# A change to a kernel

A Trainium2 kernel in Tile. Each change is traced through the code before it is run; then its result is given, and at the end why.

## The inputs

From the reference program:

~~~python
kernel_name = 'mk_sandwich_d2_jaxref_r8_917bb6'
~~~

The reference program's inputs, by name, type and shape:

~~~text
L0_attn_x: float32 [2, 1024, 256]
L0_attn_wq_codes: float32 [256, 2048]
L0_attn_wq_scales: float32 [8, 2048]
L0_attn_bq: float32 [2048]
L0_attn_wk_codes: float32 [256, 2048]
L0_attn_wk_scales: float32 [8, 2048]
L0_attn_bk: float32 [2048]
L0_attn_wv_codes: float32 [256, 2048]
L0_attn_wv_scales: float32 [8, 2048]
L0_attn_bv: float32 [2048]
L0_attn_wo_codes: float32 [2048, 256]
L0_attn_wo_scales: float32 [64, 256]
L0_attn_bo: float32 [256]
L0_ffn_gate_w: float32 [704, 256]
L0_ffn_up_w: float32 [704, 256]
L0_ffn_down_w: float32 [256, 704]
L0_ffn_gate_s: float32 [704]
L0_ffn_up_s: float32 [704]
L0_ffn_down_s: float32 [256]
L1_attn_w_attn: float32 [256, 768]
L1_attn_b_attn: float32 [768]
L1_attn_w_proj: float32 [256, 256]
L1_attn_b_proj: float32 [256]
L1_ffn_gate_w: float32 [16, 256]
L1_ffn_Wg: float32 [16, 256, 128]
L1_ffn_Wu: float32 [16, 256, 128]
L1_ffn_Wd: float32 [16, 128, 256]
L1_ffn_sWg: float32 [256, 256]
L1_ffn_sWu: float32 [256, 256]
L1_ffn_sWd: float32 [256, 256]
~~~

## The kernel

This version passes the check below. Parts that the changes do not touch are left out, as marked.

~~~python
import heapq
import math
from contextlib import ExitStack, nullcontext
import concourse.bass as bass
import concourse.tile as tile
from concourse import mybir
from concourse.masks import make_identity
F32 = mybir.dt.float32
F16 = mybir.dt.float16
BF16 = mybir.dt.bfloat16
I32 = mybir.dt.int32
AF = mybir.ActivationFunctionType
ALU = mybir.AluOpType
AX = mybir.AxisListType
PSUM = bass.MemoryType.PSUM
DRAM = bass.MemoryType.DRAM
P = 128
B, T, D = 2, 1024, 256
NT = T // P
H0, HD0 = 16, 128
INTER = 704
NI = 6
H1, HD1 = 16, 16
E, IM, TOPK = 16, 128, 8
NE = E + 2
EPS = 1e-5
NEG = -1.0e30
SC0 = 1.0 / math.sqrt(HD0)
L0_LAG = 3
WARM = 11
L1Q_BUFS = 3
XR = 2
OT_BUFS = 2
KV_POOL = (0, 0.0, 0.72)
OT_HURRY = 667
OUT_LAG = 1
FF_H = 6
M_T = 3
MS = 128.0
PAD = 224
L1_LEAD = 7
SHIFT_LAG = 2
AV_LAG = 2
L0_DVE = ((0.0, 0.1), (0.0, 0.1), (0, 0.1))
HURRY = 75
LIST = True
LN_HURRY = 580
PRE = (28, 2.61, 134, 3.67)
FFN_W = 44
LN_B = (80, 87, 84, 88, 109, 119, 119, 123)
L1_W = (51, 60)
FFN_AT = (16, 0.55)
FFN1_AT = (248, 0.65)
QKV_AT = (35, 0.9)
L1_AT = (109, 173)
L1_RATE = (0.9, 1.5)
LAST = 6
EW_AT = (262, 253, 251, 256, 262, 259, 311, 295)
R_AT = (255, 258, 258, 260)
MOE_AT = (291, 0.95)
X3_AT = (241, 247, 223, 249)
FIN_LAG = (2, 2, 2)
MOE_LAG = 6
MUL_DVE = 0.5
C_L1 = 1.35
C_FFN = (18.21, 2.02)
C_QKV = (1.64, 13.95, 2.49)
C_ST = (6.66, 4.34)
C_X3 = 13.09
C_ROUTE = (9.53, 5.07, 19.39, 4.63)
C_COST = (1.9, 0.35)
WS1 = 16.0
SC1 = 0.5
WSM = 64.0
class Net:
    def __init__(self, tc, args, stop="x4"):
        self.tc, self.nc = tc, tc.nc
        self.__dict__.update(args)
        self.stop = stop
    def rstd(self, var, eps, w):
        nc, sp = self.nc, self.small
        n = var.shape[-1]
        v = sp.tile([P, NT], F32, name="rs_v")[:, :n]
        nc.vector.tensor_scalar(v, var, eps, None, op0=ALU.add)
        y = sp.tile([P, NT], F32, name="rs_y")[:, :n]
        nc.vector.tensor_scalar(y.bitcast(I32), v.bitcast(I32), -0.5, 0x5F3759DF, op0=ALU.mult, op1=ALU.add)
        t = sp.tile([P, NT], F32, name="rs_t")[:, :n]
        for _ in range(3):
            nc.vector.scalar_tensor_tensor(t, y, -0.5, y, op0=ALU.mult, op1=ALU.mult)
            nc.vector.tensor_mul(t, t, v)
            nc.vector.scalar_tensor_tensor(y, t, 1.5, y, op0=ALU.add, op1=ALU.mult)
        return y
    def stats(self, src, n):
        nc, sp = self.nc, self.small
        mv = sp.tile([P, 4, 2], F32, name="ln_mv")
        for i in range(n):
            st = sp.tile([P, 6], F32, name="ln_st")
            nc.vector.bn_stats(st, src(i))
            nc.vector.bn_aggr(mv[:, i, :], st)
        r = self.rstd(mv[:, :n, 1], EPS, n)
        return mv, r
    def after(self, n, f):
        self.later.append([n, f])
    def tick(self):
        todo = [x for x in self.later if x[0] <= 0]
        self.later = [x for x in self.later if x[0] > 0]
        for x in self.later:
            x[0] -= 1
        for _, f in todo:
            f()
    def flush(self):
        while self.later:
            self.tick()
    def rows(self, ap, t0, n):
        return ap[t0 * P : (t0 + n) * P, :].rearrange("(t p) d -> p t d", p=P)
    def ln_hl(self, x, xn):
        mv, r = self.stats(lambda i: x[:, i, :], 2)
        for j in range(2):
            self.nc.vector.tensor_scalar(xn[:, j, :], x[:, j, :], mv[:, j, 0:1], r[:, j : j + 1],
                                         op0=ALU.subtract, op1=ALU.mult)
        hl = self.work.tile([P, 4 * D], F16, name="ln_hl", bufs=2)
        self.split(hl, xn, self.nc.gpsimd)
        return hl
    def ln_T(self, layer, b, t0, hl):
        if t0 % 4 == 0:
            self.xT[layer, b, t0 // 4] = self.new_xT(layer, b, t0 // 4)
        self.stored.add(("T", layer, b, t0))
        return self.transpose(self.xT[layer, b, t0 // 4], t0 % 4, hl)
    def get_xT(self, layer, b, t0, n=4):
        for t in range(t0, t0 + n, 2):
            assert ("T", layer, b, t) in self.stored, (layer, b, t)
        return self.xT[layer, b, t0 // 4]
    def ln_load(self, layer, b, t0):
        st = []
        def load():
            assert layer == 0 or (layer, b, t0) in self.stored
            x = self.new_y()
            with self.gate():
                self.nc.sync.dma_start(x, self.rows(self.x[layer, b, t0 // 4], t0 % 4, 2))
            st.append(self.ln_hl(x, x))
        return [load, lambda: self.ln_T(layer, b, t0, st.pop())]
    def ln_start(self, xs):
        nc = self.nc
        with self.tc.high_priority():
            mv = self.small.tile([P, NT, 2], F32, name="ln_mv8", bufs=1)
            for i in range(NT):
                st = self.small.tile([P, 6], F32, name="ln_st")
# ... lines 148 to 150 left out
            nb = self.small.tile([P, NT], F32, name="ln_nb", bufs=1)
            ready = nc.vector.scalar_tensor_tensor(nb, mv[:, :, 0], -1.0, r, op0=ALU.mult, op1=ALU.mult)
            for i in range(0, NT, 2):
# ... lines 154 to 156 left out
                for j in range(2):
# ... lines 158 to 160 left out
                    else:
                        nc.scalar.activation(x[:, j, :], x[:, j, :], AF.Identity, scale=r[:, i + j : i + j + 1],
                                             bias=nb[:, i + j : i + j + 1])
                hl = self.new_hl()[:, : 4 * D]
                self.split(hl, x, nc.gpsimd if i < 4 else nc.vector)
                self.mark = self.transpose(xT, i % 4, hl)
        return ready
    def new_xT(self, *key):
        if key == (3, 1, 1):
            assert self.moe_n >= 32
        a = key[0] in (0, 3) and key != (3, 1, 0)
        t = self.work.tile([P, 4, 4, P], F16, name="xa" if a else "xb", bufs=2)
        return t
    def split(self, hl, x, eng):
        hl = hl.rearrange("p (t a d) -> p t a d", t=2, a=2)
        self.nc.scalar.copy(hl[:, :, 0, :], x)
        eng.tensor_sub(hl[:, :, 1, :], x, hl[:, :, 0, :])
    def transpose(self, xT, i, hl):
        return self.nc.sync.dma_start_transpose(out=xT[:, i : i + 2, :, :].rearrange("p t f q -> p (t f) q"), in_=hl)
    def gate(self):
        return self.tc.issue_after(self.mark.ins) if self.mark else nullcontext()
    def new_y(self):
        return self.work.tile([P, 2, D], F32, name="y", bufs=3)
    def new_e1(self):
        self.n_e1 += 1
        if self.n_e1 % 4 < 2:
            return self.e1x[:, self.n_e1 % 4]
        return self.work.tile([P, 2, 512], F32, name="e1", bufs=2)
    def new_e(self):
        return self.work.tile([P, T], F32, name="e", bufs=3)
    def new_hl(self):
        return self.work.tile([P, 2 * T], F16, name="hl", bufs=4)
    def ln_add(self, layer, b, t0, y):
        with self.tc.high_priority(offset=LN_HURRY):
            self._ln_add(layer, b, t0, y)
    def _ln_add(self, layer, b, t0, y):
        nc, half, o = self.nc, t0 // 4, t0 % 4
        x = self.work.tile([P, 2, D], F32, name="xr", bufs=XR)
        with self.gate():
            nc.sync.dma_start(x, self.rows(self.x[layer, b, half], o, 2))
        mv, r = self.stats(lambda i: y[:, i, :], 2)
        for j in range(2):
# ... lines 203 to 206 left out
        if layer < 3:
            if o == 0:
                self.x[layer + 1, b, half] = self.dram.tile([4 * P, D], F32, name="x_d", bufs=12)
            nc.sync.dma_start(self.rows(self.x[layer + 1, b, half], o, 2), y)
            self.stored.add((layer + 1, b, t0))
            if layer < 2 or b == 1:
# ... lines 213 to 215 left out
    def split_w(self, dst_hi, dst_lo, src, scale):
        nc = self.nc
        nc.scalar.activation(dst_hi, src, AF.Copy, scale=scale)
        nc.vector.scalar_tensor_tensor(dst_lo, src, scale, dst_hi, op0=ALU.mult, op1=ALU.subtract)
    def setup(self, ctx):
        nc, tc = self.nc, self.tc
        self.const = ctx.enter_context(tc.tile_pool(name="const", bufs=1))
        self.small = ctx.enter_context(tc.tile_pool(name="small", bufs=4))
        self.work = ctx.enter_context(tc.tile_pool(name="work", bufs=1))
        self.dram = ctx.enter_context(tc.tile_pool(name="dram", bufs=2, space=DRAM))
        self.pss = ctx.enter_context(tc.tile_pool(name="pss", bufs=2, space=PSUM))
        self.psa = ctx.enter_context(tc.tile_pool(name="psa", bufs=2, space=PSUM))
        self.psp = ctx.enter_context(tc.tile_pool(name="psp", bufs=2, space=PSUM))
        c = self.const
        c.tile([P, PAD // 4], F32, name="pad")
        self.ident_f = c.tile([P, P], F32, name="ident32")
        make_identity(nc, self.ident_f)
        self.zero = c.tile([P, 8 * 33], BF16, name="zero")
# ... lines 234 to 240 left out
        self.x0 = [self.new_y() for _ in range(3)] + [self.work.tile([P, 2, D], F32, name="xr", bufs=XR)]
        for i, x in enumerate(self.x0):
            self.nc.sync.dma_start(x, self.rows(self.x_in[0], 2 * i, 2))
        self.mark = None
    def presplit(self):
        nc = self.nc
        self.pre = {}
        todo = []
        for name, src, scale in (("wa", self.wa_in, WS1), ("eg", self.eg_in, WSM),
                                 ("eu", self.eu_in, WSM), ("ed", self.ed_in, WSM)):
            n, part = src.shape[1], ("eg", "eu").index(name) if name in ("eg", "eu") else None
            if name == "eu":
                d = self.pre["ew"]
            elif name == "eg":
                d = self.pre["ew"] = self.dram.tile([P, NE, 2, 2, D], F16, name="pre_ew", bufs=1)
            else:
                d = self.pre[name] = self.dram.tile([P, 2, n], F16, name="pre_" + name, bufs=1)
            for c in range(0, n, 512):
                def f(t, d=d, c=c, scale=scale, part=part):
                    hl = self.work.tile([P, 1024], F16, name="hl_w")
                    if part is None:
                        v = hl.rearrange("p (a f) -> p a f", a=2)
                        self.split_w(v[:, 0, :], v[:, 1, :], t, scale)
                        nc.sync.dma_start(d[:, :, c : c + 512], v)
                    else:
                        v = hl.rearrange("p (e a f) -> p e a f", e=2, a=2)
                        self.split_w(v[:, :, 0, :], v[:, :, 1, :], t.rearrange("p (e f) -> p e f", e=2), scale)
                        nc.sync.dma_start(d[:, c // D : c // D + 2, part, :, :].rearrange("p e a f -> p e (a f)"),
                                          hl.rearrange("p (e x) -> p e x", e=2))
                todo.append((src[:, c : c + 512], f))
        return self.staged(todo[:3]), self.staged(todo[3:])
    def staged(self, todo):
        prev = []
        def step(src, f):
            if len(prev) == 2 or (prev and f is None):
                t, g = prev.pop(0)
                g(t)
            if f:
                t = self.work.tile(list(src.shape), F32, name="stage", tag="st", bufs=2)
                self.nc.sync.dma_start(t, src)
                prev.append((t, f))
        return [lambda x=x: step(*x) for x in todo + [(None, None)] * 2]
    def l0_setup(self):
        nc, c = self.nc, self.const
        self.bqkv = c.tile([P, 3, H0], F32, name="bqkv")
        nc.sync.dma_start(self.bqkv, self.bqkv_in)
        nc.vector.tensor_scalar(self.bqkv[:, 0, :], self.bqkv[:, 0, :], SC0, None, op0=ALU.mult)
        self.bv16 = c.tile([P, 2, H0], F16, name="bv16")
        nc.vector.tensor_copy(self.bv16[:, 0, :], self.bqkv[:, 2, :])
        nc.vector.tensor_sub(self.bv16[:, 1, :], self.bqkv[:, 2, :], self.bv16[:, 0, :])
        self.bo_bc = c.tile([P, D], F32, name="bo_bc")
        sel = self.work.tile([32, 4, 256], BF16, name="sel", tag="l1_q", bufs=L1Q_BUFS)
        self.sel = sel
        nc.gpsimd.memset(sel, 0.0)
        s = self.work.tile([8, 256], F32, name="sel_f", tag="v1", bufs=2)
# ... lines 296 to 299 left out
        sb = self.work.tile([8, 256], BF16, name="sel_b", tag="v1", bufs=2)
# ... lines 301 to 303 left out
        ss = self.work.tile([32, H0 // 2, 256], F32, name="w_s", tag="PT", bufs=3)
        nc.sync.dma_start(ss, self.w_scales.rearrange("g r f -> r g f"))
        self.w_b = self.work.tile([32, H0 // 2, 256], BF16, name="w_b", tag="l1_q", bufs=L1Q_BUFS)
# ... lines 307 to 309 left out
        self.bo_row = self.work.tile([1, D], F32, name="bo_row", tag="l1_yT32", bufs=2)
        nc.sync.dma_start(self.bo_row, self.bo.unsqueeze(0))
    def small_loads(self):
        nc, c = self.nc, self.const
        self.bqk = c.tile([P, 4], F32, name="bqk")
        nc.sync.dma_start(self.bqk, self.ba[0 : 2 * D].rearrange("(m p) -> p m", p=P))
        self.l1_bv = c.tile([P, 2], F32, name="l1_bv")
        nc.sync.dma_start(self.l1_bv, self.ba[2 * D : 3 * D].rearrange("(m p) -> p m", p=P))
        self.bp_row = c.tile([1, D], F32, name="bp_row")
        nc.sync.dma_start(self.bp_row, self.bp.unsqueeze(0))
        return self.ffn_scales()
    def l0_dequant(self, dst, codes, sc, n):
        nc = self.nc
        ps = self.psa.tile([P, 512], F32, name="psy", bufs=1)
        for k in range(2):
            nc.tensor.matmul(ps[:, 256 * k : 256 * k + 256], self.sel[:, n, k * P : (k + 1) * P],
                             sc, start=True, stop=True)
        nc.vector.tensor_mul(dst, codes, ps.rearrange("p (k f) -> p k f", k=2))
    def l0_weights(self, pair):
        nc, w = self.nc, self.work
        t = self.wq[0, pair] = w.tile([P, 3, 2, 256], BF16, name="wr", bufs=2)
        cs = w.tile([P, 2, 4, 256], F32, name="w_c", bufs=2)
        sb = self.w_b[:, pair, :]
        nc.sync.dma_start(cs, self.w_codes[pair].rearrange("k p n f -> p k n f"))
        d = self.wd[pair] = self.dram.tile([P, 4, 512], BF16, name="w_d", bufs=8)
        def kqv(n):
            self.l0_dequant(t[:, n, :, :], cs[:, :, n, :], sb, n)
            if n == 2:
                with self.gate():
                    nc.sync.dma_start(d[:, 0:3, :], t.rearrange("p n k f -> p n (k f)"))
        def o():
            t = self.wo[0, pair] = w.tile([P, 2, D], BF16, name="wo", bufs=2)
            self.l0_dequant(t, cs[:, :, 3, :], sb, 3)
            with self.gate():
                nc.sync.dma_start(d[:, 3, :], t.rearrange("p k f -> p (k f)"))
        def bias():
            ps = self.psp.tile([P, 512], F32, name="psp")
            for h2 in range(2):
                for j in range(2):
                    nc.tensor.matmul(ps[0:1, 0:D], self.bv16[:, j, 2 * pair + h2 : 2 * pair + h2 + 1], self.wo[0, pair][:, h2, :],
                                     start=(h2 == 0 and j == 0), stop=(h2 == 1 and j == 1))
            nc.vector.tensor_add(self.bo_row, self.bo_row, ps[0:1, 0:D])
        return [lambda n=n: kqv(n) for n in range(3)] + [o, bias]
    def l0_reload(self, ps, pair):
        w, d = self.work, self.wd[pair]
        t = self.wq[ps, pair] = w.tile([P, 3, 2, 256], BF16, name="wr", bufs=2)
        n = slice(0, 3) if ps == 2 else slice(1, 2)
        self.nc.sync.dma_start(t[:, n, :, :].rearrange("p n k f -> p n (k f)"), d[:, n, :])
    def l0_reload_o(self, ps, pair):
        t = self.wo[ps, pair] = self.work.tile([P, 2, D], BF16, name="wo", bufs=2)
        self.nc.sync.dma_start(t.rearrange("p k f -> p (k f)"), self.wd[pair][:, 3, :])
    def l0_bias(self):
        nc = self.nc
        d = self.dram.tile([1, D], F32, name="bo_d", bufs=1)
        nc.sync.dma_start(d, self.bo_row)
        nc.sync.dma_start(self.bo_bc, d.to_broadcast([P, D]))
    def l0_qk(self, st, which, c):
        nc = self.nc
        h = st["h"]
        w, hs = st["w"], slice((h % 2) * P, (h % 2) * P + P)
        bias = self.bqkv[:, which, h : h + 1]
        dst, sl = (st["q"], slice(0, 512)) if which == 0 else (st["k"], slice(c * 512, c * 512 + 512))
        ps = self.psp.tile([P, 512], F32, name="psp")
        for kt in range(2):
            for j in range(2):
                nc.tensor.matmul(ps, w()[:, 1 - which, kt, hs], self.xT[0, st["b"], c][:, :, 2 * j + kt, :],
                                 start=(kt == 0 and j == 0), stop=(kt == 1 and j == 1))
        if which == 0 and self.by_pool(2):
# ... lines 378 to 390 left out
    def by_pool(self, n):
        share = KV_POOL[n]
        k = self.count[n] = self.count.get(n, 0) + 1
        return int((k + 1) * share) > int(k * share)
    def scaled(self, hi, lo, ps, scale=None, bias=None):
        t = self.work.tile([P, 512], F32, name="qk32", tag="ot", bufs=OT_BUFS)
        if bias is None:
            self.nc.scalar.activation(t, ps, AF.Copy, scale=scale)
        else:
            self.nc.scalar.activation(t, ps, AF.Identity, bias=bias, scale=scale)
        if len(hi.shape) == 3:
            t = t.rearrange("p (t f) -> p t f", t=4)
        self.nc.vector.tensor_copy(hi, t)
        self.nc.gpsimd.tensor_sub(lo, t, hi)
    def l0_v(self, st, t4):
# ... lines 406 to 408 left out
        ps = self.psp.tile([P, 512], F32, name="psp")
# ... lines 410 to 425 left out
    def new_kv(self, which):
        return self.work.tile([P, 2, T], F16, name=which, bufs=2)
    def kv_store(self, st, which):
        d = self.kv[which, st["b"], st["h"]] = self.dram.tile([P, 2 * T], F16, name=which + "_d", bufs=H0)
        src = st[which] if which == "k" else st[which + "_t"]
        with self.gate():
            self.nc.sync.dma_start(d, src.rearrange("p a t -> p (a t)"))
    def kv_load(self, st, which):
        t = self.new_kv(which)
        with self.gate():
            self.nc.sync.dma_start(t.rearrange("p a t -> p (a t)"), self.kv[which, st["b"], st["h"]])
        self.set_kv(st, which, t)
    def set_kv(self, st, which, t):
        st[which] = t if which == "k" else t.rearrange("p a (t f) -> p a t f", t=8)
        st[which + "_t"] = t
    def l0_soft(self, st, qt):
        nc = self.nc
        q, k = st["q"], st["k"]
        ps = self.pss.tile([P, T], F32, name="pss")
# ... lines 445 to 450 left out
        with self.tc.high_priority(offset=HURRY):
            nm = self.small.tile([P, 1], F32, name="nm")
            nc.vector.reduce_max(nm, ps, axis=AX.X, negate=True)
            e = st["e", qt] = self.new_e()
            nc.scalar.activation(e, ps, AF.Exp, bias=nm, accum_out=st["sum"][:, qt : qt + 1])
    def numer(self, hl, e, hi_dve, lo_dve):
        nc = self.nc
        if hi_dve:
            nc.vector.tensor_copy(hl[:, 0, :], e)
        else:
            nc.scalar.copy(hl[:, 0, :], e)
        (nc.vector if lo_dve else nc.gpsimd).tensor_sub(hl[:, 1, :], e, hl[:, 0, :])
    def l0_split(self, st, qt, s):
        nc = self.nc
        e = st.pop(("e", qt))
        hl = self.new_hl().rearrange("p (a k) -> p a k", a=2)
        hi, lo = L0_DVE[min(s // 64, 2)]
        self.numer(hl, e, int((s + 1) * hi) > int(s * hi), int((s + 1) * lo) > int(s * lo))
        qq = (qt % 2) * P
        if qt % 2 == 0:
            st["PT"].append(self.work.tile([P, 16, 256], F16, name="PT", bufs=3))
        self.mark = nc.sync.dma_start_transpose(out=st["PT"][qt // 2][:, :, qq : qq + P], in_=hl.rearrange("p a k -> p (a k)"))
        if qt == 3:
            r = st["r"] = self.small.tile([P, 4], F32, name="r")
            nc.vector.reciprocal(r, st["sum"])
    def l0_av(self, st, a, part):
        nc = self.nc
        c, part = a // 2, a % 2 * 2 + part
        if c == 0 and part == 0:
            st["ps"] = self.psa.tile([P, 512], F32, name="psa", bufs=1)
# ... lines 481 to 486 left out
        if part == 3 and c == 1:
            OT = st["OT"] = self.work.tile([P, 2, 512], F16, name="OT", bufs=1)
            with self.tc.high_priority(offset=OT_HURRY):
                self.scaled(OT[:, 0, :], OT[:, 1, :], st["ps"], 1.0 / 16)
    def l0_out(self, st, t2):
        nc = self.nc
        OT, h = st["OT"], st["h"]
        if h == 0 and t2 == 0:
            self.l0_y[st["half"]] = self.work.tile([P, 4, D], F32, name="acc", bufs=2)
        acc = self.l0_y[st["half"]]
        ps = self.psp.tile([P, 512], F32, name="psp")
        for i in range(2):
# ... lines 499 to 502 left out
        for i in range(2):
# ... lines 504 to 506 left out
            if h == 0:
                nc.vector.tensor_scalar(ys, pv, r, None, op0=ALU.mult)
            else:
                nc.vector.scalar_tensor_tensor(ys, pv, r, ys, op0=ALU.mult, op1=ALU.add)
        if st["end"]:
            ys = acc[:, 2 * t2 : 2 * t2 + 2, :]
            y = self.new_y()
            nc.vector.scalar_tensor_tensor(y, ys, 16.0, self.bo_bc.unsqueeze(1).to_broadcast([P, 2, D]),
                                           op0=ALU.mult, op1=ALU.add)
            self.ln_add(0, st["b"], 4 * st["half"] + 2 * t2, y)
    def l0_attn(self, filler, between):
        heads, n, g0 = [], 256, H0 - LAST
        for p, b, half, hs in ((0, 0, 0, range(H0)), (1, 0, 1, range(H0)), (2, 1, 0, range(g0)), (2, 1, 0, range(g0, H0)),
                               (2, 1, 1, range(H0 - 2, H0)), (3, 1, 1, range(g0, H0 - 2))):
            for h in hs:
                heads.append(dict(p=p, b=b, h=h, half=half, PT=[], end=False, keep=p == 0 or g0 <= h < H0 - 2,
                                  w=lambda p=p, h=h: self.wq[p, h // 2]))
                if p == 2 and h < g0:
                    heads.append(dict(heads[-1], half=1, PT=[]))
            if h >= H0 - 2 or p == 3:
                heads[-1]["end"] = True
# ... lines 528 to 530 left out
        def on(s, f):
            jobs.setdefault(s, []).append(f)
        def tiles(st, *names):
            for x in names:
                if x == "q":
                    st["q"] = self.work.tile([P, 2, 512], F16, name="q", bufs=2)
                else:
                    self.set_kv(st, x, self.new_kv(x))
        deq = {}
        def weights(pair):
            with self.gate():
                deq[pair] = self.l0_weights(pair)
        def reload(ps, pair):
            with self.gate():
                self.l0_reload(ps, pair)
        def reload_o(ps, pair):
            with self.gate():
                self.l0_reload_o(ps, pair)
        for j, st in enumerate(heads):
            p, h, half, s = st["p"], st["h"], st["half"], 4 * j
            if p % 2 == 1:
                on(s - (5 if h == H0 - 1 else 2), lambda st=st: (tiles(st, "q"), self.l0_qk(st, 0, 1)))
                on(s - 4, lambda st=st: self.kv_load(st, "k"))
                on(s + 2, lambda st=st: self.kv_load(st, "v"))
            elif half == 0:
                on(s - 4, lambda st=st: (tiles(st, "k"), self.l0_qk(st, 1, 0)))
                on(s - 3, lambda st=st: self.l0_qk(st, 1, 1))
# ... lines 558 to 560 left out
            else:
                first = heads[j - (1 if h < g0 else 2)]
                on(s - 2, lambda st=st, h0=first: (tiles(st, "q"), self.set_kv(st, "k", h0["k_t"]), self.l0_qk(st, 0, 1)))
                on(s + 3, lambda st=st, h0=first: self.set_kv(st, "v", h0["v_t"]))
            if h % 2 == 0 and (p != 2 or half == 0):
                g = h // 2
                if p == 0:
# ... lines 568 to 581 left out
        ps = self.psp.tile([P, 512], F32, name="psp")
# ... lines 583 to 585 left out
        for s in range(-4, n + 3 + L0_LAG + 4):
            if 0 <= s < n:
                st, qt = heads[s // 4], s % 4
                if qt == 0:
                    st["sum"] = self.small.tile([P, 4], F32, name="sum")
# ... lines 591 to 606 left out
            for f in todo + [lambda: between(s, 1)]:
                f()
            if av and a % 4 == 3:
                out_todo = [None] * OUT_LAG + [lambda t2=t2, st=heads[a // 4]: self.l0_out(st, t2) for t2 in range(2)]
        assert not jobs, jobs
    def ffn_weights(self):
        nc, w, c = self.nc, self.work, self.const
        ff = w.tile([P, 4 * INTER + NI * D], BF16, name="ff")
        self.fg = ff[:, : 2 * INTER].rearrange("p (k i) -> p k i", k=2)
        self.fu = ff[:, 2 * INTER : 4 * INTER].rearrange("p (k i) -> p k i", k=2)
        self.fd = ff[:, 4 * INTER :].rearrange("p (n d) -> p n d", n=NI)
        todo = []
        def cast(dst, src):
            todo.append((src, lambda t: nc.gpsimd.tensor_copy(dst, t)))
        for src, dst in ((self.fgT, self.fg), (self.fuT, self.fu)):
            for k in range(2):
                for i in range(2):
                    sl = slice(i * INTER // 2, (i + 1) * INTER // 2)
                    cast(dst[:, k, sl], src[k * P : (k + 1) * P, sl])
        for i in range(0, 4, 2):
            cast(self.fd[:, i : i + 2, :], self.fdT[i * P : (i + 2) * P, :].rearrange("(i p) d -> p i d", p=P))
        cast(self.fd[:, 4, :], self.fdT[4 * P : 5 * P, :])
        cast(self.fd[:64, 5, :], self.fdT[5 * P :, :])
        return self.staged(todo)
    def ffn_scales(self):
        nc, c = self.nc, self.const
        gsu = c.tile([P, 2, NI], F32, name="gsu")
        gs, us = (gsu[:, i, :] for i in range(2))
        for src, dst in ((self.gate_s, gs), (self.up_s, us)):
            nc.sync.dma_start(dst[:, 0:5], src[0 : 5 * P].rearrange("(k p) -> p k", p=P))
            nc.sync.dma_start(dst[0:64, 5:6], src[5 * P : INTER].unsqueeze(1))
        self.ds_bc = c.tile([P, D], F32, name="ds_bc")
        nc.sync.dma_start(self.ds_bc, self.down_s.unsqueeze(0).to_broadcast([P, D]))
        def work():
            self.gh = c.tile([P, NI], F32, name="gh")
            self.gu = c.tile([P, NI], F32, name="gu")
            for rows, cols in ((P, slice(0, 5)), (64, slice(5, 6))):
                nc.vector.tensor_scalar(self.gh[:rows, cols], gs[:rows, cols], 0.5, None, op0=ALU.mult)
                nc.vector.scalar_tensor_tensor(self.gu[:rows, cols], gs[:rows, cols], 8.0, us[:rows, cols],
                                               op0=ALU.mult, op1=ALU.mult)
            nc.vector.tensor_scalar(self.ds_bc, self.ds_bc, 1.0 / 16, None, op0=ALU.mult)
        return work
    def ffn(self, b, half):
        nc, w = self.nc, self.work
        st = {}
        def gu(c, i):
            h = st["h", c, i] = w.tile([P, 2, 256], F16, name="ff_h", bufs=FF_H)
            rows = P if i < 5 else 64
            sl = slice(c * 2, c * 2 + 2)
            xT = self.get_xT(1, b, 4 * half + 2 * c, 2)
            isl = slice(i * P, i * P + rows)
            ps = self.psp.tile([P, 512], F32, name="psp")
            for o, wt in ((0, self.fg), (256, self.fu)):
                for kt in range(2):
                    for j in range(2):
                        nc.tensor.matmul(ps[:rows, o : o + 256], wt[:, kt, isl], xT[:, sl, 2 * j + kt, :],
                                         start=(kt == 0 and j == 0), stop=(kt == 1 and j == 1))
            pg, pu = ps[:rows, 0:256], ps[:rows, 256:512]
            th = w.tile([P, 256], F32, name="ff_t", bufs=M_T)[:rows]
            nc.scalar.activation(th, pg, AF.Tanh, scale=self.gh[:rows, i : i + 1])
            nc.vector.scalar_tensor_tensor(th, th, 1.0, pg, op0=ALU.add, op1=ALU.mult)
            nc.vector.scalar_tensor_tensor(th, pu, self.gu[:rows, i : i + 1], th, op0=ALU.mult, op1=ALU.mult)
            nc.scalar.copy(h[:rows, 0, :], th)
            nc.gpsimd.tensor_sub(h[:rows, 1, :], th, h[:rows, 0, :])
        def down(c):
            ps = self.psp.tile([P, 512], F32, name="psp")
            for t in range(2):
                for i in range(NI):
                    rows = P if i < 5 else 64
                    for j in range(2):
                        nc.tensor.matmul(ps[:, 256 * t : 256 * t + 256],
                                         st["h", c, i][:rows, j, t * P : (t + 1) * P], self.fd[:rows, i, :],
                                         start=(i == 0 and j == 0), stop=(i == NI - 1 and j == 1))
            pv = ps.rearrange("p (t f) -> p t f", t=2)
            y = self.new_y()
            nc.vector.tensor_mul(y, pv, self.ds_bc.unsqueeze(1).to_broadcast([P, 2, D]))
            self.ln_add(1, b, 4 * half + 2 * c, y)
        todo = [lambda i=i: gu(0, i) for i in range(NI)]
        todo += [lambda: None, lambda: down(0)]
        todo += [lambda i=i: gu(1, i) for i in range(NI)]
        return todo + [lambda: None, lambda: None, lambda: down(1)]
    def l1_weights(self):
        nc, p, c = self.nc, self.work, self.const
        w = p.tile([P, 2 * 2 * 4 * D], F16, name="w16", tag="w_c", bufs=2)
        wa = w[:, : 4 * 3 * D].rearrange("p (a f) -> p a f", a=2)
        self.wa16 = wa.rearrange("p a (k f) -> p a k f", k=2)
        self.wp32 = w[:, 4 * 3 * D :].bitcast(F32).rearrange("p (k f) -> p k f", k=2)
        nc.sync.dma_start(wa, self.pre["wa"])
        nc.sync.dma_start(self.wp32, self.wp_in.rearrange("p (k f) -> p k f", k=2))
        bqk = self.bqk
        nc.vector.tensor_scalar(bqk, bqk, SC1, None, op0=ALU.mult)
        m = self.work.tile([P, P], F32, name="mask_f", tag="y", bufs=3)
        nc.gpsimd.memset(m, 0.0)
        nc.gpsimd.affine_select(out=m, in_=m, pattern=[[-1, P]], compare_op=ALU.is_ge, fill=NEG,
                                base=0, channel_multiplier=1)
        self.mask = c.tile([P, P], BF16, name="mask")
        nc.vector.tensor_copy(self.mask, m)
        self.ident = c.tile([P, P], BF16, name="ident")
        nc.vector.tensor_copy(self.ident, self.ident_f)
    def l1_bias(self):
        nc, c = self.nc, self.const
        self.e1x = self.work.tile([P, 2, 2, 512], F32, name="e1x", tag="w_c", bufs=2)
        ps = self.psp.tile([P, 512], F32, name="psp")
        for k in range(2):
            nc.tensor.matmul(ps[0:1, 0:D], self.l1_bv[:, k : k + 1], self.wp32[:, k, :], start=(k == 0), stop=(k == 1))
        row = self.bp_row
        nc.vector.tensor_add(row, row, ps[0:1, 0:D])
        d = self.dram.tile([1, D], F32, name="bp_d", bufs=1)
        nc.sync.dma_start(d, row)
        self.bp_bc = c.tile([P, D], F32, name="bp_bc")
        nc.sync.dma_start(self.bp_bc, d.to_broadcast([P, D]))
    def l1_kd(self):
        nc = self.nc
        one = self.work.tile([8, 512], F16, name="l1_one", tag="y", bufs=3)
        nc.gpsimd.memset(one, MS)
        self.k_d1 = [self.dram.tile([2, 50, 4, 512], F16, name="l1_kd", bufs=4) for _ in range(4)]
        for d in self.k_d1:
            for g in range(2):
                nc.sync.dma_start(d[g, 48:50, :, :].rearrange("r j t -> (r j) t"), one)
        self.n_kd = 0
    def l1_qkv(self, b, m):
        nc, p = self.nc, self.work
        st = {}
        def qk(which, c):
            n = "qk"[which]
            sq = p.tile([P, 2, 512], F16, name="l1_sq", tag="hl_w", bufs=1)
            st[n, c] = p.tile([P, 4, 512], F16, name="l1_" + n, bufs=(L1Q_BUFS, 4)[which])
# ... lines 734 to 736 left out
            else:
                d = self.dram.tile([2, 50, 4, 512], F16, name="l1_qd", bufs=4)
            ps = self.psp.tile([P, 512], F32, name="psp")
# ... lines 740 to 753 left out
        def vv(t4):
            if t4 == 0:
                st["v"] = p.tile([P, 8, 8, 17], F32, name="v1", bufs=2)
                nc.gpsimd.memset(st["v"][:, :, :, 16:17], 1.0)
            ps = self.psp.tile([P, 512], F32, name="psp")
# ... lines 759 to 774 left out
    def l1_attn(self, b, m, st, yT):
        nc, p = self.nc, self.work
        nms, live, acc, ot = {}, {}, {}, {}
        def peak(i, j, c):
            t, w = i // 2, min((i + 1) * P - 512 * c, 512)
            ps = self.pss.tile([P, T], F32, name="pss")
# ... lines 781 to 788 left out
            with self.tc.high_priority(offset=HURRY):
                if t not in nms:
                    nms[t] = self.small.tile([P, 2, 2, 4, 2], F32, name="l1_nm", bufs=3)
                pv = ps.rearrange("p (g k) -> p g k", g=2)[:, :, :w]
                nc.vector.reduce_max(nms[t][:, i % 2, :, j, c], pv, axis=AX.X)
        def shift(t):
            nm = nms.pop(t).rearrange("p i g j c -> p (i g) j c")
            with self.tc.high_priority(offset=HURRY):
                if t < 2:
                    mx = nm[:, :, :, 0]
                else:
                    mx = self.small.tile([P, 4, 4], F32, name="l1_mx", bufs=2)
                    nc.vector.tensor_max(mx, nm[:, :, :, 0], nm[:, :, :, 1])
                sh = self.small.tile([P, 4, 2, 4], F16, name="l1_sh", bufs=2)
                nc.vector.tensor_scalar(sh[:, :, 0, :], mx, -1.0 / MS, None, op0=ALU.mult)
                nc.vector.scalar_tensor_tensor(sh[:, :, 1, :], mx, -1.0 / MS, sh[:, :, 0, :], op0=ALU.mult, op1=ALU.subtract)
            self.after(SHIFT_LAG, lambda: shift_rows(t, sh))
        def shift_rows(t, sh):
            with self.tc.high_priority(offset=HURRY):
                pt = self.psp.tile([P, 512], F32, name="psp")
                for i in range(2):
                    nc.tensor.matmul(pt[:16, i * P : (i + 1) * P], sh[:, 2 * i : 2 * i + 2, :, :].rearrange("p g a j -> p (g a j)"),
                                     self.ident, start=True, stop=True)
                sT = self.small.tile([16, 256], F16, name="l1_sT", bufs=2)
                nc.scalar.copy(sT, pt[:16, :256])
                for g in range(2):
                    nc.sync.dma_start(st["q", t // 2][64 * g + 48 : 64 * g + 50, :, (t % 2) * 256 : (t % 2 + 1) * 256],
                                      sT[8 * g : 8 * g + 8, :])
        def soft(t, j, r):
            ps = self.pss.tile([P, T], F32, name="pss")
# ... lines 819 to 836 left out
        def av(t, j, r):
            es = [live.pop((t, j + d, r)) for d in range(2)]
            if r == 0:
                acc[t] = self.psa.tile([P, 512], F32, name="psy", bufs=1)[:, :256]
# ... lines 841 to 849 left out
            if r == t:
                o = ot[t, j // 2] = p.tile([P, 256], F32, name="l1_o", bufs=2)
# ... lines 852 to 854 left out
        def rows(t):
            os = [ot.pop((t, x)) for x in range(2)]
            pt = self.psp.tile([P, 512], F32, name="psp")
# ... lines 858 to 861 left out
            r = self.small.tile([P, 2, 8], F32, name="l1_r", bufs=2)
            nc.vector.reciprocal(r, pv[:, :, :, 16])
            y = p.tile([P, 2, 2, 4, 16], F32, name="l1_y", bufs=1)
# ... lines 865 to 869 left out
        def cols(t, y):
            pt = self.psp.tile([P, 512], F32, name="psp")
            for i in range(2):
                nc.tensor.transpose(pt[:, i * P : (i + 1) * P], y[:, i, :, :, :].rearrange("p g j d -> p (g j d)"), self.ident_f)
            yT[b, t, m] = p.tile([P, 256], F32, name="l1_yT32", bufs=2)
            nc.scalar.copy(yT[b, t, m], pt[:, :256])
            if m == 1:
                self.after(FIN_LAG[2], lambda: self.l1_proj(b, t, [yT.pop((b, t, x)) for x in range(2)]))
        return peak, shift, soft, av
    def l1_proj(self, b, t, yT):
        nc = self.nc
        pp = self.psp.tile([P, 512], F32, name="psp")
        for i in range(2):
            for kt in range(2):
                nc.tensor.matmul(pp[:, D * i : D * i + D], yT[kt][:, i * P : (i + 1) * P], self.wp32[:, kt, :],
                                 start=(kt == 0), stop=(kt == 1))
        y = self.new_y()
        nc.vector.tensor_add(y, pp.rearrange("p (t f) -> p t f", t=2), self.bp_bc.unsqueeze(1).to_broadcast([P, 2, D]))
        self.ln_add(2, b, 2 * t, y)
    def l1_plan(self):
        plan = []
        for b in range(B):
            for half in range(2):
                peaks, softs, need = [], [], {}
                for t in (2 * half, 2 * half + 1):
                    for m in range(2):
                        for i in (2 * t, 2 * t + 1):
                            peaks += [(m, 0, (i, j, c)) for c in range(half + 1) for j in range(4)]
                        need[t, m] = len(peaks)
                        softs += [(m, 2, (t, j + d, r)) for j in (0, 2) for r in range(t + 1) for d in range(2)]
                steps, np, ns, shift = [], 0, 0, {}
                while np < len(peaks) or ns < len(softs):
                    ok = False
                    if ns < len(softs):
                        m, _, (t, j, r) = softs[ns]
                        ok = len(steps) >= shift.get((t, m), 1000) + L1_LEAD
                    if ok and (np == len(peaks) or np - need[2 * half, 0] - L1_LEAD >= ns * len(peaks) / len(softs)):
                        steps.append([softs[ns]])
                        if j % 2:
# ... lines 909 to 917 left out
                    else:
                        steps.append([])
                plan += [(b, half, n, x) for n, x in enumerate(steps)]
        return plan
    def moe_weights(self):
        nc, p = self.nc, self.small
        self.rg = p.tile([P, 2, 2, E], F16, name="rg", bufs=1)
        t = p.tile([P, 2, E], F32, name="rg_st", bufs=1)
        nc.sync.dma_start(t, self.rgT.rearrange("(k p) e -> p k e", p=P))
        self.split_w(self.rg[:, 0, :, :], self.rg[:, 1, :, :], t, WSM)
    def moe_load(self, e, n, tag, bufs):
        t = self.work.tile([P, n, 2, 2, 2, P], F16, name="ew", tag=tag, bufs=bufs)
        with self.gate():
            self.nc.sync.dma_start(t.rearrange("p e m a k f -> p (e m a k f)"),
                                   self.pre["ew"][:, e : e + n, :, :, :].rearrange("p e m a f -> p (e m a f)"))
        for k in range(n):
            self.ew[e + k] = t[:, k, :, :, :, :]
    def moe_loads(self):
        self.ew = {}
        places = [(0, 2, "k", 2), (2, 2, "k", 2), (4, 1, "q", 2), (5, 1, "q", 2), (6, 2, "v", 2), (8, 2, "v", 2),
                  (10, 4, "PT", 3), (14, 4, "PT", 3)]
        return [lambda x=x: self.moe_load(*x) for x in places]
    def moe(self, b):
        nc = self.nc
        st = {}
        def start(c):
# ... lines 944 to 946 left out
            ps = self.psp.tile([P, 512], F32, name="psp")
# ... lines 948 to 954 left out
            sg = self.small.tile([P, 2, E], F32, name="sg", bufs=1)
# ... lines 956 to 958 left out
            m8 = self.small.tile([P, 2, TOPK], F32, name="m8", bufs=1)
            rest = self.small.tile([P, 2, E], F32, name="rest", bufs=1)
# ... lines 961 to 965 left out
            s = self.small.tile([P, 2], F32, name="s8", bufs=1)
            nc.vector.tensor_reduce(s, m8, axis=AX.X, op=ALU.add)
            nc.vector.tensor_scalar(s, s, 1e-6, None, op0=ALU.add)
            nc.vector.reciprocal(s, s)
            for t in range(2):
# ... lines 971 to 973 left out
        def start2(c):
            if ("d", c) in st:
                return
            start(c)
            sg = st["sg", c]
            pt = self.psp.tile([P, 512], F32, name="psp")
            for t in range(2):
                nc.tensor.transpose(pt[:E, t * P : (t + 1) * P], sg[:, t, :], self.ident_f)
            cT = self.work.tile([E, 256], F32, name="cT", tag="st", bufs=2)
            nc.vector.tensor_copy(cT, pt[:E, :256])
            d = st["d", c] = self.dram.tile([E, 256], F32, name="cT_d", bufs=2)
            nc.sync.dma_start(d, cT)
        def comb(c, g):
            start2(c)
            cb = st["cb", c, g] = self.work.tile([P, 4, 256], F32, name="cb", tag="acc", bufs=2)
            nc.sync.dma_start(cb, st["d", c][4 * g : 4 * g + 4, :].unsqueeze(0).to_broadcast([P, 4, 256]))
        def unit(c, e):
            xT = self.get_xT(3, b, 2 * c, 2)
            sl = slice((c % 2) * 2, (c % 2) * 2 + 2)
            if self.l1_over and e % 2:
                ps = self.pss.tile([P, T], F32, name="pss")[:, :512]
            else:
                ps = self.psp.tile([P, 512], F32, name="psp")
# ... lines 997 to 1004 left out
            th = self.work.tile([P, 256], F32, name="m_t", tag="ff_t", bufs=M_T)
            h = self.work.tile([P, 2, 256], F16, name="m_h", tag="ff_h", bufs=FF_H)
# ... lines 1007 to 1019 left out
        def load_wd(c, e):
            wd = st["wd", c, e // 2] = self.work.tile([P, 2, 2, D], F16, name="wd", tag="wr", bufs=2)
            nc.sync.dma_start(wd.rearrange("p a e f -> p a (e f)"), self.pre["ed"][:, :, e * D : (e + 2) * D])
        def down(c, e):
            if e == 0:
                st["py", c] = self.psa.tile([P, 512], F32, name=("psa", "psy")[b * c == 3], bufs=1)
                for z in range(2):
                    nc.tensor.matmul(st["py", c][:, 256 * z : 256 * z + 256], self.zero[:, :P],
                                     self.zero[:, :256],
                                     start=(z == 0), stop=False, skip_group_check=True)
# ... lines 1030 to 1037 left out
            if e == NE - 1:
                y = self.new_y()
                nc.vector.tensor_scalar(y, py.rearrange("p (t f) -> p t f", t=2), 1.0 / (512 * WSM), None,
                                        op0=ALU.mult)
                self.ln_add(3, b, 2 * c, y)
        return dict(start=start, start2=start2, comb=comb, unit=unit, wd=load_wd, down=down)
    def moe_stream(self, m):
        seq = [(b, c, e) for b in range(B) for c in range(4) for e in range(NE)]
        n = [0, 0]
        self.moe_n, self.l1_over = 0, False
        def step():
            if n[0] < len(seq):
                b, c, e = seq[n[0]]
                f = m[b]
                if n[0] == 0:
                    f["comb"](0, 0)
                elif n[0] == 4:
                    f["comb"](0, 1)
                if e in (4, 8):
                    f["comb"](c, e // 4 + 1)
                elif e in (12, 16) and (b, c) != (B - 1, 3):
                    m[b + (c == 3)]["comb"]((c + 1) % 4, e // 4 - 3)
                if e % 2 == 0:
                    f["wd"](c, e)
                f["unit"](c, e)
                n[0] += 1
                go = n[0] > MOE_LAG
            else:
                go = True
            if go and n[1] < len(seq):
                b, c, e = seq[n[1]]
                m[b]["down"](c, e)
                n[1] += 1
        return step
    def run(self):
        nc, tc = self.nc, self.tc
        with ExitStack() as ctx:
# ... lines 1075 to 1078 left out
            side = {}
            def at(s, fs, step=1.0):
                for n, f in enumerate(fs):
                    side.setdefault(int(s + n * step), []).append(f)
            qkv, st, passes, yT = {}, {}, {}, {}
            for b in range(B):
                for m in range(2):
                    fs, st[b, m] = self.l1_qkv(b, m)
                    qkv[b, m] = [once(f) for f in fs]
            plan = self.l1_plan()
            n_b0 = sum(x[0] == 0 for x in plan)
            n_h = [sum(x[:2] == (0, h) for x in plan) for h in range(2)]
            done = [0]
            def l1_step(more=True):
                if more and done[0] < len(plan):
                    b, half, n, todo = plan[done[0]]
                    done[0] += 1
                    for m in range(2):
                        if n == 0:
                            if half == 0:
                                passes[b, m] = self.l1_attn(b, m, st[b, m], yT)
                            for f in qkv[b, m][: 3 + 3 * half]:
                                f()
                    for m, k, x in todo:
                        if k == 3:
                            self.after(AV_LAG, lambda b=b, m=m, x=x: passes[b, m][3](*x))
                        else:
                            passes[b, m][k](*x)
                self.tick()
            pre = self.presplit()
            at(PRE[0], pre[0], PRE[1])
            later = []
            at(3, [lambda: later.append(self.small_loads())])
            at(FFN_W - 4, [lambda: later[0]()])
            at(FFN_W, self.ffn_weights(), 1)
            at(PRE[2], pre[1], PRE[3])
            for n in range(4):
                for k, f in enumerate(self.ln_load(0, 1, 2 * n)):
                    at(LN_B[2 * n + k], [f])
            at(L1_W[0], [self.l1_weights])
            at(L1_W[1], [self.l1_bias, self.l1_kd])
            for n in range(2):
                for k, f in enumerate(self.ln_load(3, 0, 2 * n)):
                    at(X3_AT[2 * n + k], [f])
            for g in range(2):
                at(64 * g + 64 + FFN_AT[0], self.ffn(0, g), FFN_AT[1])
                at(64 * g + 64 + QKV_AT[0], qkv[0, 0][3 * g : 3 * g + 3] + qkv[0, 1][3 * g : 3 * g + 3], QKV_AT[1])
            at(FFN1_AT[0], self.ffn(1, 0), FFN1_AT[1])
            moe = [self.moe(b) for b in range(B)]
            moe_step = self.moe_stream(moe)
            at(R_AT[0] - 6, [self.moe_weights])
            for n, f in enumerate(self.moe_loads()):
                at(EW_AT[n], [f])
            for c in range(2):
                at(R_AT[2 * c], [lambda c=c: moe[0]["start"](c)])
                at(R_AT[2 * c + 1], [lambda c=c: moe[0]["start2"](c)])
            at(MOE_AT[0], [moe_step] * 4, MOE_AT[1])
            acc = [0.0, 0]
            def between(s, end):
                if not end:
                    g = (done[0] >= n_h[0]) + (done[0] >= n_b0)
                    go = g < 2 and s >= L1_AT[g]
                    acc[0] = min(acc[0] + L1_RATE[g], 2.0) if go else 0.0
                    acc[1] = int(acc[0])
                    acc[0] -= acc[1]
                    if acc[1] == 0 and not go and self.later:
                        self.tick()
                if acc[1] == 2 or (acc[1] and end):
                    acc[1] -= 1
                    g = (done[0] >= n_h[0]) + (done[0] >= n_b0)
                    l1_step(g < 2 and s >= L1_AT[g])
            def filler(s):
                def gated(f):
                    with self.gate():
                        f()
                return [lambda f=f: gated(f) for f in side.pop(s, [])]
            self.l0_attn(filler, between)
            for s in sorted(side):
                for f in side.pop(s):
                    f()
            if LIST:
                man.close()
            due, n_ev = [], 0
            def on(t, fs, dt=0.0, cost=0.0):
                nonlocal n_ev
                for n, f in enumerate(fs):
                    heapq.heappush(due, (t + n * dt, n_ev, f, cost))
                    n_ev += 1
            t, l1_at, n_moe, routed = 0.0, 0.0, 4, 2
            gate = [0.0, None, None]
            x3, ffn = False, self.ffn(1, 1)
            on(C_FFN[0], ffn, C_FFN[1], 1.0)
            def put_qkv(n, t):
                fs = qkv[1, 0][3 * n : 3 * n + 3] + qkv[1, 1][3 * n : 3 * n + 3]
                on(t, fs + [lambda: gate.__setitem__(n + 1, 0.0)], C_QKV[2], 1.4)
            put_qkv(0, C_QKV[0])
            hi, more = False, n_moe
            def set_routed(n):
                nonlocal routed
                routed = n
            nxt = {1: 0}
            while True:
                if not x3 and (3, 0, 6) in self.stored:
                    x3 = True
                    on(t + C_X3, [f for n in (2, 3) for f in self.ln_load(3, 0, 2 * n)], 1.0)
                    for c in (2, 3):
                        on(t + C_X3 + C_ROUTE[0] + 2 * (c - 1), [lambda c=c: moe[0]["start"](c)])
                        on(t + C_X3 + C_ROUTE[0] + 2 * (c - 1) + C_ROUTE[1],
                           [lambda c=c: (moe[0]["start2"](c), set_routed(c + 1))])
                for c in range(4):
                    if nxt[1] == c and ("T", 3, 1, 2 * c) in self.stored:
                        nxt[1] = c + 1
                        on(t + C_ROUTE[2], [lambda c=c: moe[1]["start"](c)])
                        on(t + C_ROUTE[2] + C_ROUTE[3], [lambda c=c: (moe[1]["start2"](c), set_routed(c + 5))])
                if not hi and ("T", 2, 1, 6) in self.stored:
                    hi = True
                    put_qkv(1, t + C_QKV[1])
                for g in (1, 2):
                    if gate[g] == 0.0:
                        gate[g] = t + C_ST[g - 1]
                left = done[0] < len(plan)
                g = 0 if not left or done[0] < n_b0 else 1 + plan[done[0]][1]
                busy = bool(self.later)
                moe_ok = n_moe < 18 * 8 and n_moe < 18 * routed - (6 if routed < 8 else 0)
                if due and due[0][0] <= t:
                    _, _, f, cost = heapq.heappop(due)
                    f()
                    t += cost
                elif t >= l1_at and left and gate[g] is not None and t >= gate[g]:
                    l1_step()
                    t += C_COST[1]
                    l1_at = t + C_L1 - C_COST[1]
                elif t >= l1_at and busy and (not left or gate[g] is None or gate[g] > t + 2 * C_L1):
                    l1_step(False)
                    l1_at = t + C_L1
                    t += 0.3
                elif moe_ok:
                    if not left and not busy:
                        self.l1_over = True
                    moe_step()
                    n_moe += 1
                    t += C_COST[0]
# ... lines 1221 to 1230 left out
def once(f):
    todo = [f]
    return lambda: todo and todo.pop()()
# ... lines 1234 to 1236 left out
    def heads(n, rows):
        w = [np.asarray(a[f"L0_attn_{k}_{n}"]).reshape(rows, H0 // 2, 256).transpose(1, 0, 2) for k in ("wk", "wq", "wv")]
        return w + [np.asarray(a[f"L0_attn_wo_{n}"]).reshape(H0 // 2, rows, D)]
# ... lines 1240 to 1247 left out
    def split(w):
        return np.asarray(w).reshape(2, P, -1).transpose(1, 0, 2).reshape(P, -1)
# ... lines 1250 to 1261 left out
def kernel(**inputs):
# ... lines 1263 to 1266 left out
    for n, a in _lay_out(inputs).items():
        arrays[f"in_{n}"] = a
        args[n] = nc.dram_tensor(f"in_{n}", a.shape, mybir.dt.from_np(a.dtype), kind="ExternalInput").ap()
    args["out"] = nc.dram_tensor("out_0", (B, T, D), F32, kind="ExternalOutput").ap()
# ... lines 1271 to 1275 left out
~~~

## The check

Each version is built for the chip and then run in the instruction-level simulator with its race detector on. The run must end, and the outputs must be finite and agree with the reference within bounds. A version can fail by a data race, a semaphore race, a deadlock, NaN or inf, wrong values, a read of memory that it has not written, or a refusal by the build. The simulator fills memory that was never written with NaN and refuses most reads of bytes that still belong to an earlier tile. Tile gives a tile its slot at its first write; tiles of one tag take their slots in the order in which the code first writes them, while other ready work may be reordered; a deadlock over slots is found when the kernel is built.

## Change 1, to the kernel above

~~~diff
--- before.py
+++ after.py
@@ -50,10 +50,11 @@
 LN_B = (80, 87, 84, 88, 109, 119, 119, 123)
 L1_W = (51, 60)
 FFN_AT = (16, 0.55)
-FFN1_AT = (248, 0.65)
+FFN1_AT = (244, 0.65)
 QKV_AT = (35, 0.9)
+QKV1_AT = (257, 1.0)
 L1_AT = (109, 173)
-L1_RATE = (0.9, 1.5)
+L1_RATE = (0.9, 1.7)
 LAST = 6
 EW_AT = (262, 253, 251, 256, 262, 259, 311, 295)
 R_AT = (255, 258, 258, 260)
@@ -1124,6 +1125,7 @@
                 at(64 * g + 64 + FFN_AT[0], self.ffn(0, g), FFN_AT[1])
                 at(64 * g + 64 + QKV_AT[0], qkv[0, 0][3 * g : 3 * g + 3] + qkv[0, 1][3 * g : 3 * g + 3], QKV_AT[1])
             at(FFN1_AT[0], self.ffn(1, 0), FFN1_AT[1])
+            at(QKV1_AT[0], qkv[1, 0][:3] + qkv[1, 1][:3], QKV1_AT[1])
             moe = [self.moe(b) for b in range(B)]
             moe_step = self.moe_stream(moe)
             at(R_AT[0] - 6, [self.moe_weights])
@@ -1165,13 +1167,12 @@
                     heapq.heappush(due, (t + n * dt, n_ev, f, cost))
                     n_ev += 1
             t, l1_at, n_moe, routed = 0.0, 0.0, 4, 2
-            gate = [0.0, None, None]
+            gate = [0.0, 0.0, None]
             x3, ffn = False, self.ffn(1, 1)
             on(C_FFN[0], ffn, C_FFN[1], 1.0)
             def put_qkv(n, t):
                 fs = qkv[1, 0][3 * n : 3 * n + 3] + qkv[1, 1][3 * n : 3 * n + 3]
                 on(t, fs + [lambda: gate.__setitem__(n + 1, 0.0)], C_QKV[2], 1.4)
-            put_qkv(0, C_QKV[0])
             hi, more = False, n_moe
             def set_routed(n):
                 nonlocal routed
~~~

### Trace

1. Hunk 1: `FFN1_AT` 248→244 moves `ffn(1, 0)` earlier (tags ff_h, ff_t, y, PSUM psp). `QKV1_AT = (257, 1.0)` is a new name. `L1_RATE[1]` goes 1.5→1.7. Hunk 2: six l1_qkv closures of batch 1 enter `side` (l1_q, l1_k, v1, hl_w, psp, xT key (2,1,0)). Hunk 3: `gate[1]` starts at 0.0 and `put_qkv(0, ...)` goes. No engine instruction or semaphore is new; only emission order moves.

2. Slots in `side`. `at` uses `int(s + n * step)`, so the six closures fall at 257, 258, 259, 260, 261, 262. The loop runs `range(-4, n + 3 + L0_LAG + 4)`, with n = 256: last s = 265. Anything unpopped is still run by `for s in sorted(side)`. All six are therefore emitted before the post-loop scheduler, and `once` stops a second emission in `l1_step`.

3. Rate. `acc[0] = min(acc[0] + L1_RATE[g], 2.0)`: at 1.5 the trips give 1 (rest .5), 2 (rest 0), and so on. At 1.7: 1 (rest .7), then 2.4 capped to 2.0 gives 2 (rest 0). The cadence is 1, 2, 1, 2 either way, at most a step apart at the start. The rate edit is nearly void.

4. Does `ffn(1, 0)` at 244 find its input? `get_xT(1, b, ..., 2)` asserts `("T",1,1,0)`. Batch 1 half 0 ends with head 57 (16+16+20+6−1), softmax trips 228..231. The loop tail suggests av up to 6 trips later, 237, then `[None] * OUT_LAG` and two `l0_out`: 239 and 240. The transpose likely follows within a trip or two, by about 242. gu(0,0) at 244 and gu(1,0) at int(244+8·0.65)=249 come after. The exact lag is in left-out lines of `_ln_add` and `l0_attn`.

5. Does qkv at 257 find xT (2,1,0)? Its last part comes from `down(1)`, item 16: int(244+10.4)=254; `down(0)` is at 248. A possible lag of 2 in `after` needs three ticks. With one tick at the end of 254 and one or two in each of 255 and 256, three in total or more occur before 257. The margin is thin, and the lag line is left out, so a failing assert cannot be shown. The move 248→244 is what creates it: with 248, `down(1)` would fall at 258.

6. Does batch 0 attention still hold the slots? Plan, half 0: 32 peaks, 24 softs, about 4 empty steps: 60. Half 1: 64 peaks, 56 softs, about 3 empty: 123. Starting at 109 with 0.9 per trip, half 0 ends near 175; 123 steps at 1.5 per trip end near 257. `AV_LAG` puts the last av near 259 or 260.

7. Slots one by one. l1_k has 4: batch 1 takes first those of half-0 chunks of m=0 and m=1; the late softs with r = 0 and 1 read them, m=1 until shortly before 257. l1_q has 3; the c=0 queries of batch 0 are long finished and m=0, c=1 ends near 247. v1 has 2: the m=0 slot frees near 247, m=1 near 260, and the m=1 closures run at 260..262.

8. If the count is some trips off, can a cycle form? A v1 write would wait for av of batch 0, holding one of two psp slots. That av uses `psa.tile(..., name="psy")` and `es` from pss scores; its shift_rows, the psp user, is already emitted. The release needs nothing behind the waiting write, so no cycle closes.

9. hl_w: `presplit` part two has 27+2 steps from 134 at 3.67, ending at 236, before l1_sq at 257. Closed.

10. Gate: `if gate[g] == 0.0: gate[g] = t + C_ST[g - 1]` gives 6.66 at the first pass, so batch 1 starts without `put_qkv(0)`. Its q, k, v are already emitted. `gate[2]` still comes from `put_qkv(1, ...)` under `hi`.

11. Earlier batch 1 against `assert self.moe_n >= 32`: key (3,1,1) needs t=2 of half 1, more than 100 L1 steps in, with moe steps interleaved at similar number; 32 is far passed. Half-1 queries wait for half-0 softs, which now come sooner.

12. Forecast: the riskiest access is the read of xT (2,1,0) at 257; `down(1)` at 254 plus the ticks of 254 to 256 closes it, subject to the unseen lag. An assert at build would be the first failure; no race or wrong value follows from the printed lines, since Tile orders the conflicting accesses that it sees. A pass is expected.

Verdict before the run: it passes the check (chance of passing: 76 in 100).

### Result

The version deadlocked.

~~~text
DeadlockException: Deadlock detected!
Tile psa_17221 (needed by I-17222, InstMatmult from kernel.py::1028) is waiting for a slot of tag 'psa' (without tag= or offset=, a tile's tag is its name) of pool 'psa' (bufs=1); all of that tag's slots are held by psa_16012.
Tile cb_17086 (needed by I-17087, InstDMACopy from kernel.py::990) is waiting for a slot of tag 'acc' of pool 'work' (bufs=2); all of that tag's slots are held by cb_16227, cb_16694.
Tile xr_18048 (needed by I-18049, InstDMACopy from kernel.py::201) is waiting for a slot of tag 'xr' (without tag= or offset=, a tile's tag is its name) of pool 'work' (bufs=2); all of that tag's slots are held by xr_16951, xr_17153.
Tile wd_17088 (needed by I-17089, InstDMACopy from kernel.py::1023) is waiting for a slot of tag 'wr' of pool 'work' (bufs=2); all of that tag's slots are held by wd_16840, wd_17011.
Tile ff_h_16869 (needed by I-16883, InstTensorCopy from kernel.py::670) is waiting for a slot of tag 'ff_h' (without tag= or offset=, a tile's tag is its name) of pool 'work' (bufs=6); all of that tag's slots are held by ff_h_16636, ff_h_16724, ff_h_16747, ff_h_16802, ff_h_16818, m_h_16856.
Tile psy_17937 (needed by I-17938, InstMatmult from kernel.py::842) is waiting for a slot of tag 'psy' (without tag= or offset=, a tile's tag is its name) of pool 'psa' (bufs=1); all of that tag's slots are held by psy_17734.
Tile psp_17090 (needed by I-17091, InstMatmult from kernel.py::1002) is waiting for a slot of tag 'psp' (without tag= or offset=, a tile's tag is its name) of pool 'psp' (bufs=2); all of that tag's slots are held by psp_16924, psp_17050.
Tile m_t_17063 (needed by I-17065, InstActivation from kernel.py::1008) is waiting for a slot of tag 'ff_t' of pool 'work' (bufs=3); all of that tag's slots are held by ff_t_16879, m_t_16910, m_t_17026.
If the tiles on a line above must be live at the same time, raise bufs= for their tag or give some of them another tag.
[cut]
~~~

## Trying a fix

`ff_h_16869`, the sixth h of an `ffn(1, 1)` half, lacks a slot: five ff_h and `m_h_16856` hold all six. That m_h is read by the new MoE chunk's first down, which needs `psa_17221`; `psa_16012` is freed only when the old chunk's `tensor_scalar` writes its y. That y is first written after the y of the FFN's `down`, whose 24 matmuls on `psp_16924` end just before `xr_16951` and need `ff_h_16869`. So the cycle closes. Dropping `put_qkv(0, ...)` removed 7 * 1.4 = 9.8 of cost, so unit 18 now comes before `gu(1, 5)`. A repair must keep unit 18 behind the last FFN down, which adds (2, 1, 6) to `self.stored`. Gating there needs no SBUF, unlike a larger `FF_H`. No other FFN is emitted among MoE units.

~~~diff
--- before.py
+++ after.py
@@ -1201,5 +1201,6 @@
                 g = 0 if not left or done[0] < n_b0 else 1 + plan[done[0]][1]
                 busy = bool(self.later)
-                moe_ok = n_moe < 18 * 8 and n_moe < 18 * routed - (6 if routed < 8 else 0)
+                n_max = 18 * 8 if (2, 1, 6) in self.stored else 18
+                moe_ok = n_moe < n_max and n_moe < 18 * routed - (6 if routed < 8 else 0)
                 if due and due[0][0] <= t:
                     _, _, f, cost = heapq.heappop(due)
~~~

Units 0 to 17 use the psa tile already open, so their h tiles are freed without a new y; all six ff_h can then become live and `down(1)` is emitted before unit 18. The hold lasts from about t = 42 to 51. It relies on the left-out branches moving t on when `moe_ok` is false, which the `routed` limit likely needs already. L1 gains a little on the MoE; a further slot cycle behind this one is the remaining risk. Chance of passing: 74 in 100.

The patched version passed the check.

The pass confirms that holding unit 18 back until (2, 1, 6) is stored breaks the cycle; the patched version was not run on a chip. It cures the fault for the check but orders more than the cycle needs: no MoE unit from 18 on may be emitted before the last FFN down, even where six slots would suffice. The word "must" in the try is too strong: the printed cycle needs only that `gu(1, 5)` be emitted before unit 18, so that no `m_h` of the new chunk takes the sixth slot. That overlap is given up. The times 42 and 51 were estimates, and what the left-out branches do with `t` was assumed; the pass shows only that the loop ends.

## Why change 1 failed

The deciding rule is that tiles of one tag take their slots in the order in which the code first writes them, while a slot comes free only after its last use. One FFN chunk needs all six `ff_h` slots at once, so an `m_h` among them must drain first. It cannot when its `down` waits for the single `psa` slot, whose release waits for a `y` that stands in code order behind the FFN's own `y`. The message as printed has no line for `y`; that link rests on the rule and the code.

Before the change only emission order protected these lines. The cost of `put_qkv(0, C_QKV[0])` kept the MoE stream back, likely so far that the last `down(1)` was emitted before a new MoE chunk began. `gate[1]` at 0.0 re-times the same loop. The condition on `n_max` now states that order instead of leaving it to costs.

On a chip. The build stops while the instructions are being ordered, so no program exists and nothing reaches a chip.

The trace in hindsight. No step visited the place. Step 10 treats the removed `put_qkv(0, C_QKV[0])` only as a question of who emits q, k, v and opens the gate. It was assumed that nothing else depended on its cost, although `on(C_FFN[0], ffn, C_FFN[1], 1.0)` is placed on the same `t`.

Step 1 lists `ff_h` for `ffn(1, 0)` only. `tag="ff_h", bufs=FF_H` in `unit` shows that the MoE shares it, and the post-loop `ffn(1, 1)` is the pass that meets MoE units.

Step 12 is false where it names an assert as the first failure and expects a pass: the message reports slots that lock, not an assert. For a cycle over slots the trace tested v1 alone, in step 8.

To carry over. When a change re-times a cost-driven interleaving, recheck every tag that two streams share and whose `bufs` cannot hold one consumer's whole group together with the other stream's tiles that may come among it: follow the intruder's release through single-slot tags and code-ordered first writes back to the group.
